# A change to a kernel

A Trainium2 kernel in raw Bass. Each change is traced through the code before it is run; then its result is given, and at the end why.

## The inputs

From the reference program:

~~~python
kernel_name = 'mk_conv_seq_d4_conv_nhwc256_r2_38a86e'
~~~

The reference program's inputs, by name, type and shape:

~~~text
x: float32 [64, 32, 32, 128]
L0_conv_w1: float32 [256, 256]
L0_conv_b1: float32 [256]
L0_conv_w2: float32 [256]
L0_conv_b2: float32 []
L0_conv_w_y: float32 [128]
L1_conv_Wq: float32 [128, 16]
L1_conv_bq: float32 [16]
L1_conv_Wk: float32 [128, 16]
L1_conv_bk: float32 [16]
L1_conv_Wv: float32 [128, 128]
L1_conv_bv: float32 [128]
L1_conv_gamma: float32 []
L2_conv_wq: float32 [128, 16]
L2_conv_bq: float32 [16]
L2_conv_wk: float32 [128, 16]
L2_conv_bk: float32 [16]
L2_conv_wv: float32 [128, 128]
L2_conv_bv: float32 [128]
L3_conv_w1: float32 [256, 256]
L3_conv_b1: float32 [256]
L3_conv_w2: float32 [256]
L3_conv_b2: float32 []
L3_conv_w_y: float32 [128]
~~~

## The kernel

This version passes the check below. Parts that the changes do not touch are left out, as marked.

~~~python
import math
from contextlib import ExitStack
import numpy as np
import concourse.bass as bass
from concourse import mybir
F32 = mybir.dt.float32
F32R = mybir.dt.float32r
ALU = mybir.AluOpType
ACT = mybir.ActivationFunctionType
AX_X = mybir.AxisListType.X
P = 128
SIDE = 32
CELLS = SIDE * SIDE
BATCH = 64
HID = 256
DQK = 16
BANK = 512
# ... lines 18 to 34 left out
            visit(r, y, left)
    return path
LATE, OLD, NEW, STEP, EDGE = range(5)
# ... lines 38 to 44 stand in the diff
    for n, (r, y, x) in enumerate(path):
        earlier = [level[c] for c in neighbours(y, x) if rank[c] < n]
        level[y, x] = max(earlier, default=-1 if (y, x) != (0, 0) else 0) + 1
# ... lines 48 to 60 stand in the diff
        def run(kind, key, n, a, b):
            if ops[kind] and ops[kind][-1][0] == key:
                _, n0, k, a0, b0 = ops[kind][-1]
                follows = all((s is None) == (s0 is None) and (s is None or s == s0 + k)
                              for s, s0 in ((a, a0), (b, b0)))
                if n == n0 + k and follows:
                    ops[kind][-1] = (key, n0, k + 1, a0, b0)
                    return
# ... lines 69 to 82 stand in the diff
            by_turn.setdefault((kind, t), []).append((n, a, b))
            for a, kind, t in terms[2:]:
                by_turn.setdefault((kind, t), []).append((n, None, a))
            if len(near) < 4:
                by_turn.setdefault((EDGE, len(near)), []).append((n, None, None))
            for t, d in enumerate(new, 4 - len(new)):
                by_turn.setdefault((STEP, (t, 4 / len(near))), []).append((n, None, members[lv - 1].index(d)))
        for (kind, turn), terms in sorted(by_turn.items()):
            for n, a, b in terms:
                run(kind, turn, n, a, b)
        for kind, out in ((LATE, sums_late), (OLD, sums_old), (NEW, sums_new)):
# ... lines 94 to 115 stand in the diff
IMAGES = 32
GROUPS = BATCH // IMAGES
HALVES = HID // P
WIDE = max(level_size(lv) for lv in range(LEVELS))
NC = ENDING + 1
LAYERS = 2
JOBS = LAYERS * BATCH
MT = CELLS // P
UNITS = 2 * MT
DEEP = 4
PROBS = 4
ROW_GROUP = P // 2
ROW_GROUPS = [slice(0, ROW_GROUP), slice(ROW_GROUP, P)]
COPIES = 3
# ... lines 130 to 151 stand in the diff
    return 0 <= i < JOBS
def job_layer(i):
    return i // IMAGES % LAYERS
def job_image(i):
    return i // (LAYERS * IMAGES) * IMAGES + i % IMAGES
def half(h):
    return slice(h * BANK, (h + 1) * BANK)
def tile(m):
    return slice(m * P, (m + 1) * P)
def network(nc, ctx, t):
    sb = lambda name, shape, dt=F32: ctx.enter_context(nc.sbuf_tensor(name, shape, dt))
    sem = lambda name: ctx.enter_context(nc.semaphore(name))
    psum = [ctx.enter_context(nc.psum_tensor(f"psum{n}", [P, CELLS], F32)) for n in range(4)]
    inner = [nc.dram_tensor(f"layer{n}_out", [BATCH, P, CELLS], F32, kind="Internal").ap() for n in range(3)]
    scan_in = [t["x_cells"], inner[2]]
    scan_out = [inner[0], t["y_cells"]]
# ... lines 168 to 176 stand in the diff
    w2_col = [sb(f"w2_col{n}", [P, HALVES]) for n in range(2)]
    w2wy = [[sb(f"w2wy{n}_{h}", [P, P]) for h in range(HALVES)] for n in range(2)]
    wy_col = [sb(f"wy_col{n}", [P, 1]) for n in range(2)]
    b2wy = [sb(f"b2wy{n}", [P, 1]) for n in range(2)]
# ... lines 181 to 188 stand in the diff
    shrink = [sb(f"shrink{n}", [P, MT]) for n in range(2)]
    ratio, excess, square, slope, bend, log_sum = (sb(n, [P, MT]) for n in
                                                   ("ratio", "excess", "square", "slope", "bend", "log_sum"))
    shift = [sb(f"shift{n}", [P, 2, STRIP], F32R) for n in range(2)]
    wq_rows = [sb(f"wq_rows{n}", [P, P]) for n in range(LAYERS)]
    wk_rows = [sb(f"wk_rows{n}", [P, ROW_GROUP]) for n in range(LAYERS)]
# ... lines 195 to 198 left out
    bk_rows = [sb(f"bk_rows{n}", [P, 1]) for n in range(LAYERS)]
    wv_sb = [sb(f"wv{n}", [P, P]) for n in range(LAYERS)]
    bv_col = [sb(f"bv_col{n}", [P, 1]) for n in range(LAYERS)]
    gamma_col = sb("gamma_col", [P, 1])
    ident = sb("ident", [P, P])
# ... lines 204 to 217 stand in the diff
    out_stored = [sem(f"out_stored{n}") for n in range(DEEP)]
    k_raw, k_high, k_ready = sem("k_raw"), sem("k_high"), sem("k_ready")
    q_raw, q_high, q_ready = sem("q_raw"), sem("q_high"), sem("q_ready")
    v_raw, v_ready = sem("v_raw"), sem("v_ready")
    rows_ready, row_max, row_summed = sem("rows_ready"), sem("row_max"), sem("row_summed")
    guess_ready, shrink_ready, log_turn, shift_ready = (sem(n) for n in
                                                        ("guess_ready", "shrink_ready", "log_turn", "shift_ready"))
    shift_rows, shift_placed = sem("shift_rows"), sem("shift_placed")
    keys_ready, probs_ready, mixed, out_ready = (sem(n) for n in ("keys_ready", "probs_ready", "mixed", "out_ready"))
    block = ctx.enter_context(nc.Block())
    HEADS_CLEARED = 4 * LAYERS + 4
    HEADS_IN = 16 * ((6 + 3 + 6 + 6 + 2) * LAYERS + 1)
    HEADS_READY = 18
# ... lines 231 to 249 stand in the diff
            sp.dma_start(w1_sum[n][:], w1[P:2 * P, :]).then_inc(scan_weights_in[n], 16)
            sp.dma_start(b1_col[n][:], b1.rearrange("(h p) -> p h", p=P)).then_inc(scan_weights_in[n], 16)
            sp.dma_start(w2_col[n][:], w2.rearrange("(h p) -> p h", p=P)).then_inc(scan_weights_in[n], 16)
            for h in range(HALVES):
                sp.dma_start(w2wy[n][h][:], w_y.rearrange("(a c) -> a c", a=1).to_broadcast([P, P])
                             ).then_inc(scan_weights_in[n], 16)
            sp.dma_start(wy_col[n][:], w_y.rearrange("(c a) -> c a", a=1)).then_inc(scan_weights_in[n], 16)
            sp.dma_start(b2wy[n][:], b2.to_broadcast([P, 1])).then_inc(scan_weights_in[n], 16)
        def load_heads():
            sp.wait_ge(heads_cleared, HEADS_CLEARED)
            for n, (wq, bq, wk, bk, wv, bv) in enumerate(heads):
                for g in range(COPIES):
                    rows = slice(DQK * g, DQK * (g + 1))
                    sp.dma_start(wk_rows[n][:, rows], wk).then_inc(heads_in, 16)
                    for first in (0, ROW_GROUP):
                        rows = slice(first + DQK * g, first + DQK * (g + 1))
                        sp.dma_start(wq_rows[n][:, rows], wq).then_inc(heads_in, 16)
                        sp.dma_start(bq_rows[n][rows, :], bq.rearrange("(d a) -> d a", a=1)).then_inc(heads_in, 16)
                        sp.dma_start(bk_rows[n][rows, :], bk.rearrange("(d a) -> d a", a=1)).then_inc(heads_in, 16)
                sp.dma_start(wv_sb[n][:], wv).then_inc(heads_in, 16)
                sp.dma_start(bv_col[n][:], bv.rearrange("(c a) -> c a", a=1)).then_inc(heads_in, 16)
            sp.dma_start(gamma_col[:], t["L1_conv_gamma"].to_broadcast([P, 1])).then_inc(heads_in, 16)
        def load_image(i):
            if not is_job(i):
                return
            if i >= DEEP:
                sp.wait_ge(out_stored[i % DEEP], 16 * (i // DEEP))
            if job_layer(i) > 0:
# ... lines 278 to 327 stand in the diff
            nc.gpsimd.memset(wq_rows[n][:], 0.0).then_inc(heads_cleared, 1)
            nc.gpsimd.memset(wk_rows[n][:], 0.0).then_inc(heads_cleared, 1)
            nc.gpsimd.memset(bq_rows[n][:], 0.0).then_inc(heads_cleared, 1)
            nc.gpsimd.memset(bk_rows[n][:], 0.0).then_inc(heads_cleared, 1)
        for n in range(2):
            nc.gpsimd.memset(shift[n][:].bitcast(F32), 0.0).then_inc(heads_cleared, 1)
        nc.gpsimd.memset(ident[:], 0.0).then_inc(heads_cleared, 1)
# ... lines 335 to 353 stand in the diff
            s, y, e = total[i % 2], guess[i % 2], shrink[i % 2]
            first, second = (shift[i % 2][:, :, r + TOP_ROW:r + TOP_ROW + MT].rearrange("p h (m a) -> p h m a", a=2)
                             for r in (0, ROW_GROUP))
            value = ratio[:].rearrange("p (h m) -> p h m", h=2)
            turn = LOG_TURNS * i
            pool.wait_ge(shrink_ready, i + 1)
            nc.gpsimd.tensor_tensor(ratio[:], e[:], s[:], ALU.mult).then_inc(log_turn, 1)
            pool.wait_ge(log_turn, turn + 1)
            nc.gpsimd.tensor_scalar(excess[:], ratio[:], -1.0, None, ALU.add).then_inc(log_turn, 1)
            pool.wait_ge(log_turn, turn + 2)
            nc.gpsimd.tensor_tensor(square[:], excess[:], excess[:], ALU.mult).then_inc(log_turn, 1)
            nc.gpsimd.tensor_scalar(slope[:], excess[:], 1.0 / 3.0, -0.5, ALU.mult, ALU.add).then_inc(log_turn, 1)
            pool.wait_ge(log_turn, turn + 4)
            nc.gpsimd.tensor_scalar(bend[:], square[:], -0.25, None, ALU.mult).then_inc(log_turn, 1)
            pool.wait_ge(log_turn, turn + 5)
            nc.gpsimd.tensor_tensor(slope[:], slope[:], bend[:], ALU.add).then_inc(log_turn, 1)
            pool.wait_ge(log_turn, turn + 6)
            nc.gpsimd.tensor_tensor(slope[:], slope[:], square[:], ALU.mult).then_inc(log_turn, 1)
            pool.wait_ge(log_turn, turn + 7)
            nc.gpsimd.tensor_tensor(log_sum[:], slope[:], excess[:], ALU.add).then_inc(log_turn, 1)
            pool.wait_ge(log_turn, turn + 8)
            nc.gpsimd.tensor_tensor(log_sum[:], log_sum[:], y[:], ALU.add).then_inc(log_turn, 1)
            pool.wait_ge(log_turn, turn + 9)
            nc.gpsimd.tensor_tensor(ratio[:], top[i % 2][:], log_sum[:], ALU.subtract).then_inc(log_turn, 1)
            pool.wait_ge(log_turn, turn + 10)
            positive(pool, shift_rows, 2 * (i - 1))
            nc.gpsimd.tensor_copy(first[:, :, :, 0], value).then_inc(log_turn, 1)
            nc.gpsimd.tensor_copy(second[:, :, :, 0], value).then_inc(log_turn, 1)
            pool.wait_ge(log_turn, turn + 12)
            nc.gpsimd.tensor_tensor(first[:, :, :, 1], value, first[:, :, :, 0], ALU.subtract
# ... lines 384 to 397 stand in the diff
            dve.wait_ge(scan_weights_in[n], 16 * 8)
            nc.vector.tensor_scalar(w1_sum[n][:], w1_sum[n][:], 0.25, None, ALU.mult).then_inc(scan_weights_ready, 1)
            nc.vector.tensor_tensor(b2wy[n][:], b2wy[n][:], wy_col[n][:], ALU.mult).then_inc(scan_weights_ready, 1)
            for h in range(HALVES):
                nc.vector.tensor_scalar(w2wy[n][h][:], w2wy[n][h][:], w2_col[n][:, h:h + 1], None,
                                        ALU.mult).then_inc(scan_weights_ready, 1)
            dve.wait_ge(scan_weights_ready, (n + 1) * (2 + HALVES))
        def prepare_heads():
            dve.wait_ge(heads_in, HEADS_IN)
            nc.vector.tensor_copy(ident_r[:], ident[:]).then_inc(heads_ready, 1)
            nc.vector.tensor_tensor(bv_col[0][:], bv_col[0][:], gamma_col[:], ALU.mult).then_inc(heads_ready, 1)
            nc.vector.tensor_scalar(wv_sb[0][:], wv_sb[0][:], gamma_col[:], None, ALU.mult).then_inc(heads_ready, 1)
            turn = 3
            for a, g in LOW_COPY.items():
                first = slice(DQK * g, DQK * (g + 1))
                second = slice(ROW_GROUP + DQK * g, ROW_GROUP + DQK * (g + 1))
                nc.vector.tensor_reduce(low_rows[a][:], ident[:, first], AX_X, ALU.add).then_inc(heads_ready, 1)
                nc.vector.tensor_reduce(other_rows[:], ident[:, second], AX_X, ALU.add).then_inc(heads_ready, 1)
                turn += 2
                dve.wait_ge(heads_ready, turn)
# ... lines 418 to 420 left out
                dve.wait_ge(heads_ready, turn)
            nc.vector.tensor_reduce(top_ones[:], ident[:, TOP_ROW:TOP_ROW + 2], AX_X, ALU.add
                                    ).then_inc(heads_ready, 1)
            nc.vector.tensor_reduce(other_rows[:], ident[:, ROW_GROUP + TOP_ROW:ROW_GROUP + TOP_ROW + 2], AX_X,
                                    ALU.add).then_inc(heads_ready, 1)
            turn += 2
            dve.wait_ge(heads_ready, turn)
            nc.vector.tensor_tensor(top_ones[:], top_ones[:], other_rows[:], ALU.add).then_inc(heads_ready, 1)
            turn += 1
            dve.wait_ge(heads_ready, turn)
            for n in range(LAYERS):
                nc.vector.tensor_tensor(low_bias["k"][n][:], low_rows["k"][:], bk_rows[n][:], ALU.mult
                                        ).then_inc(heads_ready, 1)
                nc.vector.tensor_tensor(low_bias["q"][n][:], low_rows["q"][:], bq_rows[n][:], ALU.mult
                                        ).then_inc(heads_ready, 1)
                turn += 2
                dve.wait_ge(heads_ready, turn)
# ... lines 438 to 494 stand in the diff
                    positive(dve, shift_ready, i - 1)
                dve.wait_ge(rows_ready, MT * i + m + 1)
                nc.vector.reduce_max(top[i % 2][:, m:m + 1], rows_ps[m % 2][:], AX_X, negate=True
                                     ).then_inc(row_max, 1)
        def split_keys(i):
            if is_job(i):
# ... lines 501 to 505 left out
                nc.vector.scalar_tensor_tensor(k[i % 3][:], misc_ps, bk_rows[n][:], k[i % 3][:],
                                               ALU.add, ALU.subtract).then_inc(k_ready, 1)
        def split_queries(i, h):
            if is_job(i):
                n = job_layer(i)
                dve.wait_ge(q_raw, 2 * i + h + 1)
                nc.vector.tensor_scalar(q[i % 3][:, half(h)], misc_ps, low_rows["q"][:], low_bias["q"][n][:],
                                        ALU.mult, ALU.add).then_inc(q_high, 1)
                dve.wait_ge(q_high, 2 * i + h + 1)
                nc.vector.scalar_tensor_tensor(q[i % 3][:, half(h)], misc_ps, bq_rows[n][:], q[i % 3][:, half(h)],
                                               ALU.add, ALU.subtract).then_inc(q_ready, 1)
# ... lines 517 to 521 left out
        def guess_log(i):
            if is_job(i):
                dve.wait_ge(row_summed, MT * (i + 1))
                nc.vector.tensor_scalar(guess[i % 2][:], total[i % 2][:].bitcast(mybir.dt.int32), LN2 / 2.0**23,
                                        -(127.0 - 0.043) * LN2, ALU.mult, ALU.add).then_inc(guess_ready, 1)
        def output(i, h):
            if is_job(i):
                dve.wait_ge(mixed, UNITS * i + MT * (h + 1))
                nc.vector.scalar_tensor_tensor(x[i % DEEP][:, half(h)], mix_ps, bv_col[job_layer(i)][:],
                                               x[i % DEEP][:, half(h)], ALU.add, ALU.add).then_inc(out_ready, 1)
        def attention(j, s):
# ... lines 533 to 543 left out
            if s == 7:
                place_shift(j + 1, 0)
# ... lines 546 to 572 stand in the diff
                nc.scalar.activation(rows_ps[m % 2][:], rows_ps[m % 2][:], ACT.Exp, bias=top[i % 2][:, m:m + 1],
                                     accum_out=total[i % 2][:, m:m + 1]).then_inc(row_summed, 1)
        def values(i, h):
            if is_job(i):
                act.wait_ge(v_raw, 2 * i + h + 1)
                nc.scalar.activation(v[i % 2][:, half(h)], misc_ps, ACT.Copy).then_inc(v_ready, 1)
        def shrink_sums(i):
            if is_job(i):
                act.wait_ge(guess_ready, i + 1)
                nc.scalar.activation(shrink[i % 2][:], guess[i % 2][:], ACT.Exp, scale=-1.0).then_inc(shrink_ready, 1)
        def attention(j, s):
# ... lines 584 to 586 left out
            if s == 5:
                shrink_sums(j + 1)
# ... lines 589 to 637 stand in the diff
            h, n = u // MT, u % MT
            g, m = n % 2, n // 2
            if n == 0:
                pe.wait_ge(shift_placed, 2 * i + h + 1)
            positive(pe, probs_ready, UNITS * i + u - 1)
            nc.tensor.matmul(keys_ps[g], k[i % 3][ROW_GROUPS[g], tile(m)], q[i % 3][ROW_GROUPS[g], half(h)],
                             start=True, stop=True).then_inc(keys_ready, 1)
        def row_energies(i, m):
# ... lines 646 to 653 left out
            for g in range(2):
                mm = nc.tensor.matmul(rows_ps[m % 2][:, half(g)], q[i % 3][ROW_GROUPS[g], tile(m)],
                                      k[i % 3][ROW_GROUPS[g], :], start=True, stop=True)
            mm.then_inc(rows_ready, 1)
        def mix(i, u):
# ... lines 659 to 661 left out
            pe.wait_ge(probs_ready, UNITS * i + u + 1)
            if u == 0:
                pe.wait_ge(v_ready, 2 * i + 2)
# ... lines 665 to 671 stand in the diff
                return
            pe.wait_ge(x_in[i % DEEP], 16 * (i // DEEP + 1))
            positive(pe, q_ready, 2 * i)
            positive(pe, shift_placed, 2 * (i - 1))
            for g in range(2):
                mm = nc.tensor.matmul(misc_ps[ROW_GROUPS[g], :], wk_rows[job_layer(i)][:], x[i % DEEP][:, half(g)],
                                      start=True, stop=True)
            mm.then_inc(k_raw, 1)
# ... lines 680 to 688 left out
        def project_values(i, h):
            if not is_job(i):
                return
            if h == 0:
                pe.wait_ge(q_ready, 2 * min(i + 2, JOBS))
# ... lines 694 to 696 left out
            for m in range(MT // 2):
                mm = nc.tensor.matmul(misc_ps[:, tile(m)], x[i % DEEP][:, tile(h * MT // 2 + m)],
                                      wv_sb[job_layer(i)][:], start=True, stop=True)
            mm.then_inc(v_raw, 1)
        def spread_shift(i, h):
# ... lines 702 to 709 left out
            for m in range(MT // 2):
                mm = nc.tensor.matmul(misc_ps[:, tile(m)], shift[i % 2][:, h, 2 * m:2 * m + P], ident_r[:],
                                      start=True, stop=True)
            mm.then_inc(shift_rows, 1)
        def attention(j, s):
# ... lines 715 to 725 left out
            if s == 7:
                spread_shift(j + 1, 0)
# ... lines 728 to 744 stand in the diff
def kernel(**inputs):
    import concourse.bacc as bacc
    from concourse.bass_utils import run_bass_kernel_spmd
    arrays = {n: np.asarray(a) for n, a in inputs.items()}
    x = arrays.pop("x").reshape(BATCH, CELLS, P)[:, GRID, :]
# ... lines 750 to 754 left out
    t["y_cells"] = nc.dram_tensor("y_cells", [BATCH, P, CELLS], F32, kind="ExternalOutput").ap()
# ... lines 756 to 760 left out
~~~

## The check

Each version is built for the chip and then run in the instruction-level simulator with its race detector on. The run must end, and the outputs must be finite and agree with the reference within bounds. A version can fail by a data race, a semaphore race, a deadlock, NaN or inf, wrong values, a read of memory that it has not written, or a refusal by the build. The simulator fills memory that was never written with NaN and refuses most reads of bytes that still belong to an earlier tile.

## Change 1, to the kernel above

~~~diff
--- before.py
+++ after.py
@@ -38,7 +38,7 @@
 def neighbours(y, x):
     near = ((y - 1, x), (y + 1, x), (y, x - 1), (y, x + 1))
     return [(a, b) for a, b in near if 0 <= a < SIDE and 0 <= b < SIDE]
-def wavefront():
+def levels_of_cells():
     path = spiral_path()
     rank = {(y, x): n for n, (_, y, x) in enumerate(path)}
     level, ring = {}, {}
@@ -48,13 +48,48 @@
         ring[y, x] = r
     ending = {path[n][1:] for n in range(1, CELLS) if n + 1 == CELLS or path[n + 1][0] != path[n][0]}
     order = sorted(level, key=lambda c: (c in ending, level[c], ring[c]))
-    at = {c: n for n, c in enumerate(order)}
-    levels = max(level.values()) + 1
-    members = [[c for c in order if level[c] == lv] for lv in range(levels)]
-    starts = [sum(len([c for c in m if c not in ending]) for m in members[:lv]) for lv in range(levels + 1)]
-    ends = [next((at[c] for c in m if c in ending), None) for m in members]
+    return rank, level, ending, order
+RANK, LEVEL, ENDING_CELLS, ORDER = levels_of_cells()
+LEVELS = max(LEVEL.values()) + 1
+STARTS = [sum(LEVEL[c] < lv and c not in ENDING_CELLS for c in ORDER) for lv in range(LEVELS + 1)]
+OWN_LEVEL = [LEVEL[c] for c in ORDER]
+CHUNK = 96
+WINDOW = 5 * CHUNK
+def chunk_levels():
+    first = [0, 2]
+    for lv in range(2, LEVELS):
+        if STARTS[lv + 1] - STARTS[first[-1]] > CHUNK and lv > first[-1]:
+            first.append(lv)
+    return first + [LEVELS]
+CHUNKS = chunk_levels()
+ENDING = len(CHUNKS) - 1
+def chunk_cells(k):
+    return slice(STARTS[-1], CELLS) if k == ENDING else slice(STARTS[CHUNKS[k]], STARTS[CHUNKS[k + 1]])
+def chunk_size(k):
+    return chunk_cells(k).stop - chunk_cells(k).start
+def chunk_places():
+    places, cursor = {ENDING: 0, 0: chunk_size(ENDING)}, 0
+    kept = chunk_size(ENDING) + chunk_size(0)
+    for k in range(1, ENDING):
+        if cursor + chunk_size(k) > WINDOW:
+            cursor = 0
+        places[k] = kept + cursor
+        cursor += chunk_size(k)
+    return places, kept + WINDOW
+PLACES, ARENA = chunk_places()
+PLACE = [PLACES[k] + n for k in range(ENDING + 1) for n in range(chunk_size(k))]
+def chunk_places_of(k):
+    return slice(PLACES[k], PLACES[k] + chunk_size(k))
+def earlier_tenants(k):
+    mine = range(PLACES[k], PLACES[k] + chunk_size(k))
+    return [e for e in range(1, k) if k < ENDING and set(mine) & set(range(PLACES[e], PLACES[e] + chunk_size(e)))]
+def wavefront():
+    at = {c: PLACE[n] for n, c in enumerate(ORDER)}
+    position = {c: n for n, c in enumerate(ORDER)}
+    members = [[c for c in ORDER if LEVEL[c] == lv] for lv in range(LEVELS)]
+    ends = [next((at[c] for c in m if c in ENDING_CELLS), None) for m in members]
     sums_late, sums_old, sums_new, steps, edges = [], [], [], [], []
-    first_read, last_read = [level[c] for c in order], [level[c] for c in order]
+    first_read, last_read = list(OWN_LEVEL), list(OWN_LEVEL)
     for lv, cells in enumerate(members):
         ops = {kind: [] for kind in (LATE, OLD, NEW, STEP, EDGE)}
         by_turn = {}
@@ -69,14 +104,14 @@
             ops[kind].append((key, n, 1, a, b))
         for n, c in enumerate(cells):
             near = neighbours(*c)
-            late = sorted((d for d in near if rank[d] > rank[c]), key=rank.get, reverse=True)
-            early = sorted((d for d in near if rank[d] < rank[c]), key=rank.get)
-            old = [d for d in early if level[d] < lv - 1]
-            new = [d for d in early if level[d] == lv - 1]
-            assert all(level[d] > lv for d in late) and len(late + old) > 0 and len(late + old + new) == len(near)
+            late = sorted((d for d in near if RANK[d] > RANK[c]), key=RANK.get, reverse=True)
+            early = sorted((d for d in near if RANK[d] < RANK[c]), key=RANK.get)
+            old = [d for d in early if LEVEL[d] < lv - 1]
+            new = [d for d in early if LEVEL[d] == lv - 1]
+            assert all(LEVEL[d] > lv for d in late) and len(late + old) > 0 and len(late + old + new) == len(near)
             for d in near:
-                first_read[at[d]] = min(first_read[at[d]], lv)
-                last_read[at[d]] = max(last_read[at[d]], lv)
+                first_read[position[d]] = min(first_read[position[d]], lv)
+                last_read[position[d]] = max(last_read[position[d]], lv)
             terms = ([(at[d], LATE, t) for t, d in enumerate(late)] + [(at[d], OLD, t) for t, d in enumerate(old)]
                      + [(at[d], NEW, t) for t, d in enumerate(new, 4 - len(new))])
             (a, _, _), (b, kind, t) = terms[:2]
@@ -94,22 +129,11 @@
             out.append([o[1:] for o in ops[kind]])
         steps.append([(n, k, b, factor) for (_, factor), n, k, _, b in ops[STEP]])
         edges.append([(n, k, count) for count, n, k, _, _ in ops[EDGE]])
-    grid = np.array([y * SIDE + x for y, x in order])
-    return grid, starts, ends, sums_late, sums_old, sums_new, steps, edges, first_read, last_read
-GRID, STARTS, ENDS, SUMS_LATE, SUMS_OLD, SUMS_NEW, STEPS, EDGES, FIRST_READ, LAST_READ = wavefront()
-LEVELS = len(STARTS) - 1
-def chunk_levels():
-    first = [0, 2]
-    for lv in range(2, LEVELS):
-        if STARTS[lv + 1] - STARTS[first[-1]] > CELLS // 8 and lv > first[-1]:
-            first.append(lv)
-    return first + [LEVELS]
-CHUNKS = chunk_levels()
-ENDING = len(CHUNKS) - 1
+    grid = np.array([y * SIDE + x for y, x in ORDER])
+    return grid, ends, sums_late, sums_old, sums_new, steps, edges, first_read, last_read
+GRID, ENDS, SUMS_LATE, SUMS_OLD, SUMS_NEW, STEPS, EDGES, FIRST_READ, LAST_READ = wavefront()
 def level_size(lv):
     return STARTS[lv + 1] - STARTS[lv] + (ENDS[lv] is not None)
-def chunk_cells(k):
-    return slice(STARTS[-1], CELLS) if k == ENDING else slice(STARTS[CHUNKS[k]], STARTS[CHUNKS[k + 1]])
 def positive(engine, semaphore, value):
     if not isinstance(value, int) or value > 0:
         engine.wait_ge(semaphore, value)
@@ -130,22 +154,35 @@
 LOW_COPY = {"q": 0, "k": 1}
 TOP_ROW = 54
 STRIP = P + MT
+EARLY = JOBS - 12
 LN2 = math.log(2.0)
-OWN_LEVEL = [lv for lv in range(LEVELS) for _ in range(STARTS[lv], STARTS[lv + 1])]
-OWN_LEVEL += [lv for lv in range(LEVELS) if ENDS[lv] is not None]
-def late_count(lv):
-    return sum(len(SUMS_LATE[v]) for v in range(lv))
-def turn_count(lv):
-    return sum(len(kind[v]) for kind in (SUMS_OLD, SUMS_NEW, EDGES, STEPS) for v in range(lv))
-LATE_ROUND, TURN_ROUND = late_count(LEVELS), turn_count(LEVELS)
+JOIN = 64
+A, B, BOTH = range(3)
+STREAMS = (A, B, BOTH)
+SPAN = {A: range(JOIN), B: range(JOIN), BOTH: range(JOIN, LEVELS)}
+PICTURES = {A: slice(0, IMAGES), B: slice(IMAGES, BATCH), BOTH: slice(0, BATCH)}
+def count(c):
+    return PICTURES[c].stop - PICTURES[c].start
+def levels_done(n, c, lv):
+    return n * len(SPAN[c]) + lv + 1 - SPAN[c].start
+def late_count(n, c, lv):
+    per = [len(SUMS_LATE[v]) for v in SPAN[c]]
+    return n * sum(per) + sum(per[:lv - SPAN[c].start])
+def step_turns(c, lv):
+    return len(STEPS[lv]) * (2 if (c, lv) == (BOTH, JOIN) else 1)
+def turn_count(n, c, lv):
+    per = [len(SUMS_OLD[v]) + len(SUMS_NEW[v]) + len(EDGES[v]) + step_turns(c, v) for v in SPAN[c]]
+    return n * sum(per) + sum(per[:lv - SPAN[c].start])
+def streams_at(lv):
+    return (A, B) if lv < JOIN else (BOTH,)
 def own_parts(lv):
     n = STARTS[lv + 1] - STARTS[lv]
-    return [(0, n, STARTS[lv])] * (n > 0) + ([(n, 1, ENDS[lv])] if ENDS[lv] is not None else [])
-def columns(t, lv, o=0, k=None):
-    n = level_size(lv)
-    return t[:, 0:IMAGES * n].rearrange("p (b n) -> p b n", b=IMAGES)[:, :, o:o + (n if k is None else k)]
-def cells(t, lv):
-    return t[:, :, 0:level_size(lv)]
+    return [(0, n, PLACE[STARTS[lv]])] * (n > 0) + ([(n, 1, ENDS[lv])] if ENDS[lv] is not None else [])
+def columns(t, c, lv, o=0, k=None):
+    n, b = level_size(lv), count(c)
+    return t[:, 0:b * n].rearrange("p (b n) -> p b n", b=b)[:, :, o:o + (n if k is None else k)]
+def cells(t, c, lv):
+    return t[:, PICTURES[c], 0:level_size(lv)]
 def first_chunks(lv, first_use):
     return [k for k in range(NC) if min(first_use[chunk_cells(k)]) == lv]
 def is_job(i):
@@ -168,9 +205,10 @@
     scan_weights = [[t[f"L{n}_conv_{w}"] for w in ("w1", "b1", "w2", "b2", "w_y")] for n in (0, 3)]
     heads = [[t[f"L1_conv_{w}"] for w in ("Wq", "bq", "Wk", "bk", "Wv", "bv")],
              [t[f"L2_conv_{w}"] for w in ("wq", "bq", "wk", "bk", "wv", "bv")]]
-    arena = sb("arena", [P, IMAGES, CELLS])
-    near = [sb(f"near{n}", [P, IMAGES, WIDE]) for n in range(2)]
-    hidden = [sb(f"hidden{h}", [P, IMAGES, WIDE]) for h in range(HALVES)]
+    arena = sb("arena", [P, BATCH, ARENA])
+    shared = [sb(f"shared{n}", [P, BATCH * WIDE]) for n in range(4)]
+    near = [shared[n][:].rearrange("p (b n) -> p b n", b=BATCH) for n in range(2)]
+    hidden = [shared[2 + h][:].rearrange("p (b n) -> p b n", b=BATCH) for h in range(HALVES)]
     w1_own = [sb(f"w1_own{n}", [P, HID]) for n in range(2)]
     w1_sum = [sb(f"w1_sum{n}", [P, HID]) for n in range(2)]
     b1_col = [sb(f"b1_col{n}", [P, HALVES]) for n in range(2)]
@@ -181,8 +219,8 @@
     x = [sb(f"x{n}", [P, CELLS]) for n in range(DEEP)]
     q = [sb(f"q{n}", [P, CELLS], F32R) for n in range(3)]
     k = [sb(f"k{n}", [P, BANK], F32R) for n in range(3)]
-    v = [sb(f"v{n}", [P, CELLS]) for n in range(2)]
-    probs = [sb(f"probs{n}", [P, BANK]) for n in range(PROBS)]
+    v = shared[:2]
+    probs = [shared[2 + n // 2][:, half(n % 2)] for n in range(PROBS)]
     top = [sb(f"top{n}", [P, MT]) for n in range(2)]
     total = [sb(f"total{n}", [P, MT]) for n in range(2)]
     guess = [sb(f"guess{n}", [P, MT]) for n in range(2)]
@@ -204,14 +242,17 @@
     ident_r = sb("ident_r", [P, P], F32R)
     rows_ps, keys_ps = [psum[0], psum[3]], [psum[1][:, half(h)] for h in range(2)]
     mix_ps, misc_ps = psum[2][:, half(0)], psum[2][:, half(1)]
-    pre = [[psum[n][:, half(h)] for h in range(HALVES)] for n in range(2)]
-    step = [psum[2][:, half(n)] for n in range(2)]
+    def pre(c, lv, h):
+        return psum[c if c != BOTH else 3 * (1 - lv % 2)][:, half(h)]
+    def step(c, lv):
+        return psum[2][:, half(c)] if c != BOTH else psum[1][:, half(lv % 2)]
     scan_weights_in = [sem(f"scan_weights_in{n}") for n in range(2)]
     scan_weights_ready = sem("scan_weights_ready")
-    loaded = [sem(f"loaded{c}") for c in range(NC)]
-    stored = [sem(f"stored{c}") for c in range(NC)]
-    late_ready, near_turn, pre_ready = sem("late_ready"), sem("near_turn"), sem("pre_ready")
-    tanh_ready, step_ready, updated = sem("tanh_ready"), sem("step_ready"), sem("updated")
+    loaded = [[sem(f"loaded{g}_{k}") for k in range(NC)] for g in range(GROUPS)]
+    stored = [[sem(f"stored{g}_{k}") for k in range(NC)] for g in range(GROUPS)]
+    late_ready, near_turn, pre_ready, tanh_ready, step_ready, updated = (
+        [sem(f"{name}{c}") for c in STREAMS]
+        for name in ("late_ready", "near_turn", "pre_ready", "tanh_ready", "step_ready", "updated"))
     heads_cleared, ident_filled, heads_in, heads_ready = (sem(n) for n in
                                                           ("heads_cleared", "ident_filled", "heads_in", "heads_ready"))
     x_in = [sem(f"x_in{n}") for n in range(DEEP)]
@@ -231,19 +272,20 @@
     LOG_TURNS = 13
     @block.sync
     def _(sp):
-        def load(r, c):
-            if r > 0:
-                sp.wait_ge(stored[c], 16 * r)
-                sp.wait_ge(updated, (r - 1) * LEVELS + max(LAST_READ[chunk_cells(c)]) + 1)
-            images = slice(r % GROUPS * IMAGES, (r % GROUPS + 1) * IMAGES)
-            sp.dma_start(arena[:, :, chunk_cells(c)],
-                         scan_in[r // GROUPS][images, :, chunk_cells(c)].rearrange("b c n -> c b n")
-                         ).then_inc(loaded[c], 16)
-        def store(r, c):
-            sp.wait_ge(updated, r * LEVELS + max(OWN_LEVEL[chunk_cells(c)]) + 1)
-            images = slice(r % GROUPS * IMAGES, (r % GROUPS + 1) * IMAGES)
-            sp.dma_start(scan_out[r // GROUPS][images, :, chunk_cells(c)].rearrange("b c n -> c b n"),
-                         arena[:, :, chunk_cells(c)]).then_inc(stored[c], 16)
+        def wait_level(g, n, lv):
+            c = g if lv < JOIN else BOTH
+            sp.wait_ge(updated[c], levels_done(n, c, lv))
+        def load(n, g, k):
+            for e in earlier_tenants(k):
+                sp.wait_ge(stored[g][e], 16 * (n + 1))
+                wait_level(g, n, max(LAST_READ[chunk_cells(e)]))
+            sp.dma_start(arena[:, PICTURES[g], chunk_places_of(k)],
+                         scan_in[n][PICTURES[g], :, chunk_cells(k)].rearrange("b c n -> c b n")
+                         ).then_inc(loaded[g][k], 16)
+        def store(n, g, k):
+            wait_level(g, n, max(OWN_LEVEL[chunk_cells(k)]))
+            sp.dma_start(scan_out[n][PICTURES[g], :, chunk_cells(k)].rearrange("b c n -> c b n"),
+                         arena[:, PICTURES[g], chunk_places_of(k)]).then_inc(stored[g][k], 16)
         def load_scan_weights(n):
             w1, b1, w2, b2, w_y = scan_weights[n]
             sp.dma_start(w1_own[n][:], w1[0:P, :]).then_inc(scan_weights_in[n], 16)
@@ -278,50 +320,47 @@
                 e = i - IMAGES
                 sp.wait_ge(out_stored[e % DEEP], 16 * (e // DEEP + 1))
             elif i % IMAGES == 0:
-                for c in range(NC):
-                    sp.wait_ge(stored[c], 16 * (i // (LAYERS * IMAGES) + 1))
+                for k in range(NC):
+                    sp.wait_ge(stored[i // (LAYERS * IMAGES)][k], 16)
             sp.dma_start(x[i % DEEP][:], inner[job_layer(i)][job_image(i), :, :]).then_inc(x_in[i % DEEP], 16)
         def store_image(i):
             if is_job(i):
                 sp.wait_ge(out_ready, 2 * i + 2)
                 sp.dma_start(inner[job_layer(i) + 1][job_image(i), :, :], x[i % DEEP][:]
                              ).then_inc(out_stored[i % DEEP], 16)
-        def scan(r, follow):
-            for c in range(ENDING - 1):
-                store(r, c)
-                if follow and c >= 2:
-                    load(r + 1, c - 1)
-            if follow:
-                load(r + 1, 0)
-            store(r, ENDING)
-            if follow:
-                load(r + 1, ENDING)
-                load(r + 1, ENDING - 2)
-            store(r, ENDING - 1)
-            if follow:
-                load(r + 1, ENDING - 1)
+        def first_loads(n, g):
+            for k in (0, ENDING, *range(1, ENDING)):
+                if not earlier_tenants(k):
+                    load(n, g, k)
+        def follow(n):
+            done = {("store", k): max(OWN_LEVEL[chunk_cells(k)]) for k in range(NC)}
+            done |= {("load", k): max(max(LAST_READ[chunk_cells(e)]) for e in earlier_tenants(k))
+                     for k in range(NC) if earlier_tenants(k)}
+            for what, k in sorted(done, key=lambda d: (done[d], d[0] == "load", d[1])):
+                for g in range(GROUPS):
+                    (store if what == "store" else load)(n, g, k)
         with nc.allow_non_contiguous_dma(reason="small weight columns"):
             load_scan_weights(0)
-            for c in (ENDING, *range(ENDING)):
-                load(0, c)
+            first_loads(0, A)
             load_scan_weights(1)
+            first_loads(0, B)
             load_heads()
-            for r in range(GROUPS):
-                scan(r, r + 1 < GROUPS)
+            follow(0)
             for j in range(-3, JOBS + 1):
                 for s in range(MT):
                     if s == 2:
                         store_image(j - 1)
                     if s == 4:
                         load_image(j + 3)
+                if j == EARLY:
+                    first_loads(1, A)
             for b in range(DEEP):
                 sp.wait_ge(out_stored[b], 16 * (JOBS // DEEP))
-            for c in (ENDING, *range(ENDING)):
-                load(GROUPS, c)
-            for r in range(GROUPS, 2 * GROUPS):
-                scan(r, r + 1 < 2 * GROUPS)
-            for c in range(NC):
-                sp.wait_ge(stored[c], 16 * 2 * GROUPS)
+            first_loads(1, B)
+            follow(1)
+            for g in range(GROUPS):
+                for k in range(NC):
+                    sp.wait_ge(stored[g][k], 16 * 2)
     @block.gpsimd
     def _(pool):
         for n in range(LAYERS):
@@ -335,19 +374,23 @@
         pool.wait_ge(heads_cleared, 4 * LAYERS + 3)
         nc.gpsimd.affine_select(out=ident[:], in_=ident[:], compare_op=ALU.not_equal, fill=1.0,
                                 base=0, pattern=[[-1, P]], channel_multiplier=1).then_inc(heads_cleared, 1)
-        def late_sums(r, lv):
-            for c in first_chunks(lv, FIRST_READ):
-                pool.wait_ge(loaded[c], 16 * (r + 1))
+        def late_sums(n, c, lv):
+            for g in (A, B) if c == BOTH else (c,):
+                for k in first_chunks(lv, FIRST_READ):
+                    pool.wait_ge(loaded[g][k], 16 * (n + 1))
             if lv >= 2:
-                pool.wait_ge(pre_ready, (r * LEVELS + lv - 1) * HALVES)
-            else:
-                positive(pool, pre_ready, r * LEVELS * HALVES)
-            for n, (o, w, s0, s1) in enumerate(SUMS_LATE[lv]):
-                out = near[lv % 2][:, :, o:o + w]
+                for e in STREAMS if c == BOTH else (c,):
+                    if lv - 2 in SPAN[e]:
+                        pool.wait_ge(pre_ready[e], levels_done(n, e, lv - 2) * HALVES)
+            turn = late_count(n, c, lv)
+            for o, w, s0, s1 in SUMS_LATE[lv]:
+                out = near[lv % 2][:, PICTURES[c], o:o + w]
                 if s0 is None:
-                    pool.wait_ge(late_ready, r * LATE_ROUND + late_count(lv) + n)
-                in0 = out if s0 is None else arena[:, :, s0:s0 + w]
-                nc.gpsimd.tensor_tensor(out, in0, arena[:, :, s1:s1 + w], ALU.add).then_inc(late_ready, 1)
+                    pool.wait_ge(late_ready[c], turn)
+                in0 = out if s0 is None else arena[:, PICTURES[c], s0:s0 + w]
+                nc.gpsimd.tensor_tensor(out, in0, arena[:, PICTURES[c], s1:s1 + w], ALU.add
+                                        ).then_inc(late_ready[c], 1)
+                turn += 1
         def log_sums(i):
             if not is_job(i):
                 return
@@ -384,14 +427,15 @@
                                     ).then_inc(log_turn, 1)
             nc.gpsimd.tensor_tensor(second[:, :, :, 1], value, first[:, :, :, 0], ALU.subtract
                                     ).then_inc(shift_ready, 1)
-        for r in range(GROUPS):
+        def scan(n):
             for lv in range(LEVELS):
-                late_sums(r, lv)
+                for c in streams_at(lv):
+                    late_sums(n, c, lv)
+        scan(0)
         for j in range(-2, JOBS + 1):
             log_sums(j + 1)
-        for r in range(GROUPS, 2 * GROUPS):
-            for lv in range(LEVELS):
-                late_sums(r, lv)
+        pool.wait_ge(mixed, UNITS * JOBS)
+        scan(1)
     @block.vector
     def _(dve):
         def prepare_scan(n):
@@ -438,57 +482,72 @@
                 nc.vector.tensor_tensor(bk_rows[n][:], bk_rows[n][:], top_ones[:], ALU.add).then_inc(heads_ready, 1)
                 turn += 1
             dve.wait_ge(heads_ready, HEADS_READY)
-        def sums(r, lv):
-            dve.wait_ge(late_ready, r * LATE_ROUND + late_count(lv + 1))
-            turn = r * TURN_ROUND + turn_count(lv)
+        def sums(n, c, lv):
+            dve.wait_ge(late_ready[c], late_count(n, c, lv + 1))
+            turn = turn_count(n, c, lv)
             if SUMS_OLD[lv]:
-                dve.wait_ge(updated, r * LEVELS + lv - 1)
-            n = 0
-            for op in (*SUMS_OLD[lv], *SUMS_NEW[lv]):
-                o, w, s0, s1 = op
-                out = near[lv % 2][:, :, o:o + w]
-                if s0 is None and n > 0:
-                    dve.wait_ge(near_turn, turn + n)
-                in0 = out if s0 is None else arena[:, :, s0:s0 + w]
-                if n < len(SUMS_OLD[lv]):
-                    nc.vector.tensor_tensor(out, in0, arena[:, :, s1:s1 + w], ALU.add).then_inc(near_turn, 1)
+                for e in STREAMS if c == BOTH else (c,):
+                    if lv - 2 in SPAN[e]:
+                        dve.wait_ge(updated[e], levels_done(n, e, lv - 2))
+            done = 0
+            for o, w, s0, s1 in (*SUMS_OLD[lv], *SUMS_NEW[lv]):
+                out = near[lv % 2][:, PICTURES[c], o:o + w]
+                if s0 is None and done > 0:
+                    dve.wait_ge(near_turn[c], turn + done)
+                in0 = out if s0 is None else arena[:, PICTURES[c], s0:s0 + w]
+                in1 = arena[:, PICTURES[c], s1:s1 + w]
+                if done < len(SUMS_OLD[lv]):
+                    nc.vector.tensor_tensor(out, in0, in1, ALU.add).then_inc(near_turn[c], 1)
                 else:
-                    nc.vector.scalar_tensor_tensor(out, arena[:, :, s1:s1 + w], b2wy[r // GROUPS][:], in0,
-                                                   ALU.add, ALU.add).then_inc(near_turn, 1)
-                n += 1
-            for o, w, count in EDGES[lv]:
-                out = near[lv % 2][:, :, o:o + w]
-                if n > 0:
-                    dve.wait_ge(near_turn, turn + n)
-                nc.vector.tensor_scalar(out, out, 4.0 / count, None, ALU.mult).then_inc(near_turn, 1)
-                n += 1
-        def add_steps(r, lv):
-            n = len(SUMS_OLD[lv]) + len(SUMS_NEW[lv]) + len(EDGES[lv])
-            turn = r * TURN_ROUND + turn_count(lv)
-            dve.wait_ge(near_turn, turn + n)
-            written = set()
-            for o, w, s1, factor in STEPS[lv]:
-                if written & set(range(o, o + w)):
-                    dve.wait_ge(near_turn, turn + n)
-                written |= set(range(o, o + w))
-                out = near[lv % 2][:, :, o:o + w]
-                nc.vector.scalar_tensor_tensor(out, columns(step[(lv - 1) % 2], lv - 1, s1, w), factor, out,
-                                               ALU.mult, ALU.add).then_inc(near_turn, 1)
-                n += 1
-        def update(r, lv):
-            dve.wait_ge(step_ready, r * LEVELS + lv + 1)
-            if lv + 1 < LEVELS:
-                add_steps(r, lv + 1)
-            for o, w, position in own_parts(lv):
-                own = arena[:, :, position:position + w]
-                ins = nc.vector.scalar_tensor_tensor(own, columns(step[lv % 2], lv, o, w), b2wy[r // GROUPS][:], own,
+                    nc.vector.scalar_tensor_tensor(out, in1, b2wy[n][:], in0, ALU.add, ALU.add
+                                                   ).then_inc(near_turn[c], 1)
+                done += 1
+            for o, w, near_cells in EDGES[lv]:
+                out = near[lv % 2][:, PICTURES[c], o:o + w]
+                if done > 0:
+                    dve.wait_ge(near_turn[c], turn + done)
+                nc.vector.tensor_scalar(out, out, 4.0 / near_cells, None, ALU.mult).then_inc(near_turn[c], 1)
+                done += 1
+        def add_steps(n, c, lv):
+            done = len(SUMS_OLD[lv]) + len(SUMS_NEW[lv]) + len(EDGES[lv])
+            turn = turn_count(n, c, lv)
+            dve.wait_ge(near_turn[c], turn + done)
+            for e in streams_at(lv - 1) if c == BOTH else (c,):
+                dve.wait_ge(step_ready[e], levels_done(n, e, lv - 1))
+                written = set()
+                for o, w, s1, factor in STEPS[lv]:
+                    if written & set(range(o, o + w)):
+                        dve.wait_ge(near_turn[c], turn + done)
+                    written |= set(range(o, o + w))
+                    out = near[lv % 2][:, PICTURES[e], o:o + w]
+                    nc.vector.scalar_tensor_tensor(out, columns(step(e, lv - 1), e, lv - 1, s1, w), factor, out,
+                                                   ALU.mult, ALU.add).then_inc(near_turn[c], 1)
+                    done += 1
+        def update(n, c, lv):
+            dve.wait_ge(step_ready[c], levels_done(n, c, lv))
+            for o, w, place in own_parts(lv):
+                own = arena[:, PICTURES[c], place:place + w]
+                ins = nc.vector.scalar_tensor_tensor(own, columns(step(c, lv), c, lv, o, w), b2wy[n][:], own,
                                                      ALU.add, ALU.add)
-            ins.then_inc(updated, 1)
-        def scan(r):
-            for lv in range(LEVELS):
+            ins.then_inc(updated[c], 1)
+        def scan(n):
+            for c in (A, B):
+                sums(n, c, 1)
+            for lv in range(JOIN - 1):
+                for c in (A, B):
+                    add_steps(n, c, lv + 1)
+                    update(n, c, lv)
+                    if lv + 2 < JOIN:
+                        sums(n, c, lv + 2)
+            sums(n, BOTH, JOIN)
+            add_steps(n, BOTH, JOIN)
+            for c in (A, B):
+                update(n, c, JOIN - 1)
+            for lv in range(JOIN, LEVELS):
                 if lv + 1 < LEVELS:
-                    sums(r, lv + 1)
-                update(r, lv)
+                    sums(n, BOTH, lv + 1)
+                    add_steps(n, BOTH, lv + 1)
+                update(n, BOTH, lv)
         def row_maximum(i, m):
             if is_job(i):
                 if m == 0:
@@ -546,27 +605,26 @@
             if s == 0:
                 place_shift(j, 1)
         prepare_scan(0)
-        for r in range(GROUPS):
-            scan(r)
+        scan(0)
         prepare_heads()
         prepare_scan(1)
         for j in range(-2, JOBS + 1):
             for s in range(MT):
                 attention(j, s)
-        for r in range(GROUPS, 2 * GROUPS):
-            scan(r)
+        dve.wait_ge(mixed, UNITS * JOBS)
+        scan(1)
     @block.scalar
     def _(act):
-        def squash(r, lv):
+        def squash(n, c, lv):
             for h in range(HALVES):
-                act.wait_ge(pre_ready, (r * LEVELS + lv) * HALVES + h + 1)
-                nc.scalar.activation(cells(hidden[h], lv), columns(pre[lv % 2][h], lv), ACT.Tanh,
-                                     bias=b1_col[r // GROUPS][:, h:h + 1]).then_inc(tanh_ready, 1)
+                act.wait_ge(pre_ready[c], (levels_done(n, c, lv) - 1) * HALVES + h + 1)
+                nc.scalar.activation(cells(hidden[h], c, lv), columns(pre(c, lv, h), c, lv), ACT.Tanh,
+                                     bias=b1_col[n][:, h:h + 1]).then_inc(tanh_ready[c], 1)
         def exponentials(i, u):
             if is_job(i):
                 act.wait_ge(keys_ready, UNITS * i + u + 1)
                 positive(act, mixed, UNITS * i + u - PROBS + 1)
-                nc.scalar.activation(probs[u % PROBS][:], keys_ps[u % 2], ACT.Exp).then_inc(probs_ready, 1)
+                nc.scalar.activation(probs[u % PROBS], keys_ps[u % 2], ACT.Exp).then_inc(probs_ready, 1)
         def row_sums(i, m):
             if is_job(i):
                 act.wait_ge(row_max, MT * i + m + 1)
@@ -589,49 +647,63 @@
             if s in (5, 6):
                 values(j + 1, s - 5)
         act.wait_ge(scan_weights_in[0], 16 * 8)
-        for r in range(GROUPS):
-            for lv in range(LEVELS):
-                squash(r, lv)
+        for lv in range(LEVELS):
+            for c in streams_at(lv):
+                squash(0, c, lv)
+        act.wait_ge(updated[BOTH], len(SPAN[BOTH]))
         act.wait_ge(heads_in, HEADS_IN)
         act.wait_ge(scan_weights_in[1], 16 * 8)
         for j in range(-2, JOBS + 1):
             for s in range(MT):
                 attention(j, s)
-        for r in range(GROUPS, 2 * GROUPS):
-            for lv in range(LEVELS):
-                squash(r, lv)
+        act.wait_ge(mixed, UNITS * JOBS)
+        for lv in range(LEVELS):
+            for c in streams_at(lv):
+                squash(1, c, lv)
     @block.tensor
     def _(pe):
-        def own_products(r, lv):
-            for c in first_chunks(lv, OWN_LEVEL):
-                pe.wait_ge(loaded[c], 16 * (r + 1))
+        def own_products(n, c, lv):
+            for g in (A, B) if c == BOTH else (c,):
+                for k in first_chunks(lv, OWN_LEVEL):
+                    pe.wait_ge(loaded[g][k], 16 * (n + 1))
             for h in range(HALVES):
-                for n, (o, w, position) in enumerate(own_parts(lv)):
-                    nc.tensor.matmul(columns(pre[lv % 2][h], lv, o, w), w1_own[r // GROUPS][:, tile(h)],
-                                     arena[:, :, position:position + w], start=(n == 0), stop=False,
+                for m, (o, w, place) in enumerate(own_parts(lv)):
+                    nc.tensor.matmul(columns(pre(c, lv, h), c, lv, o, w), w1_own[n][:, tile(h)],
+                                     arena[:, PICTURES[c], place:place + w], start=(m == 0), stop=False,
                                      skip_group_check=True)
-        def near_products(r, lv):
+        def near_products(n, c, lv):
             if lv == 0:
-                pe.wait_ge(late_ready, r * LATE_ROUND + late_count(1))
+                pe.wait_ge(late_ready[c], late_count(n, c, 1))
             else:
-                pe.wait_ge(near_turn, r * TURN_ROUND + turn_count(lv + 1))
+                pe.wait_ge(near_turn[c], turn_count(n, c, lv + 1))
             for h in range(HALVES):
-                nc.tensor.matmul(columns(pre[lv % 2][h], lv), w1_sum[r // GROUPS][:, tile(h)],
-                                 cells(near[lv % 2], lv), start=False, stop=True,
-                                 skip_group_check=True).then_inc(pre_ready, 1)
-        def steps(r, lv):
+                nc.tensor.matmul(columns(pre(c, lv, h), c, lv), w1_sum[n][:, tile(h)],
+                                 cells(near[lv % 2], c, lv), start=False, stop=True,
+                                 skip_group_check=True).then_inc(pre_ready[c], 1)
+        def steps(n, c, lv):
+            if c != BOTH:
+                positive(pe, updated[c], levels_done(n, c, lv - 1))
             for h in range(HALVES):
-                pe.wait_ge(tanh_ready, (r * LEVELS + lv) * HALVES + h + 1)
-                mm = nc.tensor.matmul(columns(step[lv % 2], lv), w2wy[r // GROUPS][h][:], cells(hidden[h], lv),
+                pe.wait_ge(tanh_ready[c], (levels_done(n, c, lv) - 1) * HALVES + h + 1)
+                mm = nc.tensor.matmul(columns(step(c, lv), c, lv), w2wy[n][h][:], cells(hidden[h], c, lv),
                                       start=(h == 0), stop=(h == HALVES - 1))
-            mm.then_inc(step_ready, 1)
-        def scan(r):
-            own_products(r, 0)
-            for lv in range(LEVELS):
-                near_products(r, lv)
-                steps(r, lv)
+            mm.then_inc(step_ready[c], 1)
+        def scan(n):
+            for c in (A, B):
+                own_products(n, c, 0)
+                near_products(n, c, 0)
+            for lv in range(JOIN):
+                for c in (A, B):
+                    steps(n, c, lv)
+                    if lv + 1 < JOIN:
+                        own_products(n, c, lv + 1)
+                        near_products(n, c, lv + 1)
+            own_products(n, BOTH, JOIN)
+            for lv in range(JOIN, LEVELS):
+                near_products(n, BOTH, lv)
+                steps(n, BOTH, lv)
                 if lv + 1 < LEVELS:
-                    own_products(r, lv + 1)
+                    own_products(n, BOTH, lv + 1)
         def key_energies(i, u):
             if not is_job(i):
                 return
@@ -665,7 +737,7 @@
             if m == 0:
                 positive(pe, out_ready, 2 * i + h)
             t = m % 2 * (MT // 2) + m // 2
-            nc.tensor.matmul(mix_ps, v[i % 2][:, tile(t)], probs[u % PROBS][:], start=(m == 0),
+            nc.tensor.matmul(mix_ps, v[i % 2][:, tile(t)], probs[u % PROBS], start=(m == 0),
                              stop=(m == MT - 1)).then_inc(mixed, 1)
         def project_keys(i):
             if not is_job(i):
@@ -728,17 +800,15 @@
             for u in (2 * s - 2, 2 * s - 1):
                 mix(j + u // UNITS, u % UNITS)
         pe.wait_ge(scan_weights_ready, 2 + HALVES)
-        for r in range(GROUPS):
-            scan(r)
+        scan(0)
         pe.wait_ge(heads_ready, HEADS_READY)
-        pe.wait_ge(updated, GROUPS * LEVELS)
+        pe.wait_ge(updated[BOTH], len(SPAN[BOTH]))
         for j in range(-2, JOBS + 1):
             for s in range(MT):
                 attention(j, s)
         pe.wait_ge(scan_weights_ready, 2 * (2 + HALVES))
         pe.wait_ge(out_ready, 2 * JOBS)
-        for r in range(GROUPS, 2 * GROUPS):
-            scan(r)
+        scan(1)
 def build(nc, t):
     with ExitStack() as ctx:
         network(nc, ctx, t)
~~~

### Trace

1. Hunks in order.
- Level computation becomes `levels_of_cells`. `CHUNK`, `WINDOW`, `PLACES`, `PLACE`, `earlier_tenants` are new, and `at` now means an arena place.
- `JOIN = 64`, streams `A`, `B`, `BOTH`, and per-stream counters `levels_done`, `late_count`, `turn_count`.
- `arena` is `[P, BATCH, ARENA]`. Four `shared` tensors carry near/v and hidden/probs.
- `pre` and `step` become functions over the PSUM banks. The scan semaphores become per stream, `loaded`/`stored` per group and chunk.
- SP: new `load`, `store`, `first_loads`, `follow`, and an early load at `j == EARLY`.
- Pool, DVE, ACT, PE: scan routines per stream, with new waits on `mixed` and `updated[BOTH]`.

2. Names and definition order. `STARTS`, `CHUNKS` and `PLACE` are built before `wavefront()`, and `NC` and `WIDE` after it. `for k in range(NC)` in the SP body makes `k` local there, and SP never uses the key tensors. The edge loop renames its variable to `near_cells`, so the function `count` is not hidden. Nothing is undefined.

3. Do places match cells? `PLACE` concatenates chunks in `ORDER` order, with ENDING last at places starting from 0. `own_parts` takes `PLACE[STARTS[lv]]` as one run, and a level never straddles chunks because `chunk_levels` cuts at levels. `run` merges only when places follow each other. `FIRST_READ` and `LAST_READ` are indexed by `position`, matching `chunk_cells`. The mapping holds.

4. Space. The old arena is 32*1024*4 = 131072 bytes per partition. The new one is 64*4 = 256 bytes per place, with 480 window places plus ENDING and chunk 0. With 48 kept places that is 135168. No growth is visible; the exact level sizes rest on left-out `spiral_path`.

5. Widths. `v[i % 2][:, half(1)]` needs 1024 columns of `shared`, so `BATCH * WIDE` >= 1024, i.e. WIDE >= 16. The old `pre` of 32*WIDE in a bank gives WIDE <= 16. For BOTH, 64*n <= 512 needs n <= 8 from level 64 on. These numbers depend on the left-out path; `JOIN = 64` and the aliasing are consistent with WIDE = 16, but printed lines do not prove it.

6. PSUM in the A/B phase. A uses psum0 for `pre` and psum2 half 0 for `step`; B uses psum1 and psum2 half 1. `pre` is now single: can `own_products(A, 1)` overwrite level 0 while ACT reads? `steps(A, 0)` waits `tanh_ready[A]` at 1 and 2 first, on the same in-order PE. `step` is single too: `steps(A, 1)` waits `updated[A]` >= 1, and `add_steps(A, 1)` precedes `update(A, 0)` on DVE. At n=1, lv=0 the value is 64, already reached. Both are closed.

7. PSUM at the join. `pre(BOTH, 64)` is psum3 and `pre(BOTH, 65)` psum0. `step(BOTH, 64)` is psum1 half 0, where `pre(B, 63, 0)` was; ACT finished it because `steps(B, 63)` waited for tanh. `add_steps(BOTH, 64)` reads psum2 for both streams, then updates read it; PE writes psum2 no more in that scan. At level 66 psum1 half 0 is rewritten after `near_turn` of 66, produced in DVE iteration 65, behind `update(64)`. PE level 65 writes half 1 while DVE may read half 0: different banks.

8. Counters. `late_count(n, A, 64)` covers the whole span; BOTH at 64 begins at 0. `step_turns(BOTH, 64)` is twice `len(STEPS[64])`, and `add_steps` loops over A and B there, incrementing `near_turn[BOTH]` each time. `near_products` at 64 waits for `turn_count(n, BOTH, 65)`, exactly that sum. Level 0 makes no DVE ops: the old wait for `turn_count` could not have been met otherwise.

9. Values. NEW sums read the arena before the update of level lv-1, then add `b2wy` and the step. DVE runs `sums(c, 1)` before `update(c, 0)`, `sums(c, lv + 2)` after `update(c, lv)` and before `update(c, lv + 1)`; `sums(BOTH, 64)` stands before `update(A, 63)`. OLD sums wait for `updated[e]` at lv-2. All match the old arithmetic.

10. near and hidden reuse. Pool at BOTH 64 waits `pre_ready` of A and B for level 62 (63*2 = 126), at 65 for 63 (128), at 66 for BOTH level 64 (2). DVE writes near[0] at 64 behind both updates of level 62. ACT overwrites hidden at lv after `pre_ready` of lv, issued by PE after `steps(lv-1)`.

11. Cycle? PE: near A0, near B0, steps A0, near A1 (needs `add_steps(A, 1)`, which needs step A0), steps B0. DVE: add A1, update A0, sums A2 (pool needs `pre_ready[A]` of level 0), add B1. Each wait is met. At the join DVE needs late 64, then steps A63 and B63, all issued before PE blocks on near 64. At the last level nothing further is awaited.

12. Window reloads. `load(n, g, k)` waits for the tenants' stores and for their `LAST_READ`; `follow` sorts by those levels, stores before loads, so SP never waits for a store it has not issued. Could a tenant be read later than chunk k is needed? Update of lv-1 needs the late sums of lv, so `LAST_READ` must be at most two levels below `FIRST_READ`. With a window of `5 * CHUNK` the margin looks wide, yet the path is left out, so this stays the main unproved point.

13. Boundary to attention. v overlays near, and probs overlays hidden. ACT, the writer of both, waits `updated[BOTH]` for the full span, which follows all PE reads. PE also waits for it before touching banks. Returning, Pool, DVE and ACT each wait `mixed` >= UNITS*JOBS, so every read of v and probs has ended before near or hidden is written. PE waits `out_ready`, and `mixed` implies the exponentials were read.

14. Early load at j = 116. It writes arena images 0..31. SP waited `stored[0][k]` at job 0 and `stored[1][k]` at job 64, and the store of chunk ENDING waited for the last level, so no scan-0 access remains. The source is `inner[2]` for images 0..31, written by jobs 32..63; `load_image` up to job 118 waited `out_stored` past those. `first_loads(1, B)` follows the waits for all `out_stored`. `loaded` rises from 16 to 32 only after the first round's waiters passed. The Trainium skill's DMA page asks for the completion semaphore before a dependent DMA, and these waits supply it.

15. Weighing. No printed line fails. The riskiest new access is the window load over an earlier chunk, closed by `wait_level(g, n, max(LAST_READ[chunk_cells(e)]))`; the residual risk is a deadlock from too tight a window, or a BOTH level wider than eight cells. The forecast is a pass.

Verdict before the run: it passes the check (chance of passing: 77 in 100).

### Result

The version passed the check. It also gave the right result on a Trainium2 chip.

## Why change 1 passed

A near version failed with a data race:

~~~text
RaceCondition: Single-core race (core 0)
READ(shared0) without proper synchronization with prior op WRITE(shared0) which is DVE instruction #17, but this READ is only synchronized with DVE instructions through #15.
[cut]
~~~

From that version to this one:

~~~diff
--- before.py
+++ after.py
@@ -513,5 +513,5 @@
             turn = turn_count(n, c, lv)
             dve.wait_ge(near_turn[c], turn + done)
-            for e in streams_at(lv - 1):
+            for e in streams_at(lv - 1) if c == BOTH else (c,):
                 dve.wait_ge(step_ready[e], levels_done(n, e, lv - 1))
                 written = set()
@@ -682,4 +682,6 @@
                                  skip_group_check=True).then_inc(pre_ready[c], 1)
         def steps(n, c, lv):
+            if c != BOTH:
+                positive(pe, updated[c], levels_done(n, c, lv - 1))
             for h in range(HALVES):
                 pe.wait_ge(tanh_ready[c], (levels_done(n, c, lv) - 1) * HALVES + h + 1)
~~~

The riskiest place is the pair of half-batch streams, which share one DVE loop but keep separate counters and one `step` bank each (one half of `psum[2]`). `turn_count` allows `len(STEPS[lv])` increments per stream, doubled only for `(BOTH, JOIN)`. The line `for e in streams_at(lv - 1) if c == BOTH else (c,)` makes `add_steps` match that.

Up to level `JOIN`, the near version looped over A and B for every `c`. Calls for A and for B each wrote both halves of `near` and incremented their own `near_turn[c]` for both. The counts ran ahead of `turn_count`, so `near_products` could pass its wait while DVE writes to `near` were outstanding. The message fits: the read of `shared0`, which is `near[0]`, is synchronized only through DVE #15, while the write is #17. The message does not name the reader: by the counts it is likely a DVE operation of `sums`, which reads `near` behind a wait on the same count.

The other hunk closes a different hazard. `add_steps(B, 63)` precedes `update(B, 62)`, so `near_turn[B]` alone would let `steps(B, 63)` rewrite the bank that the update reads. `positive(pe, updated[c], levels_done(n, c, lv - 1))` orders them. Omitting only that wait was not run. The rule, from the code: increments per level must equal what the waits count, and a single buffer needs a wait that covers its last reader.

The trace in hindsight. Steps 6 and 8 decided it: the `updated[c]` wait, and the match between `step_turns` and the `add_steps` loop.

Step 12 is false in "`LAST_READ` must be at most two levels below `FIRST_READ`": the load needs the old tenant's last read at least two levels below, since `updated` can reach only `FIRST_READ - 2` first.

Step 14 is false in "`load_image` up to job 118": the `EARLY` test follows the `s` loop, so at j = 116 `load_image(j + 3)` has reached job 119. Its conclusion stands.

Steps 4, 5 and 12 rested on the left-out `spiral_path`. The pass settles the space, the level widths and the window's freedom from deadlock.

To carry over. When a kernel's loop is split into streams with their own semaphores, recount each stream's increments per level against the function its waits use, especially at the join, and check that a buffer made single has a wait that covers its last reader, not just an earlier one.
